# A change to a kernel

A Trainium2 kernel in raw Bass. Each change is traced through the code before it is run; then its result is given, and at the end why.

## The inputs

The reference program's inputs, by name, type and shape:

~~~text
L0_attn_x: float32 [2, 2048, 256]
L0_attn_W_in: float32 [256, 1024]
L0_attn_conv_w: float32 [4, 1, 512]
L0_attn_conv_b: float32 [512]
L0_attn_W_x: float32 [512, 96]
L0_attn_W_dt: float32 [64, 512]
L0_attn_b_dt: float32 [512]
L0_attn_A_log: float32 [512, 16]
L0_attn_D: float32 [512]
L0_attn_W_out: float32 [512, 256]
L0_ffn_gate_w: float32 [15, 256]
L0_ffn_fc1_w: float32 [15, 512, 256]
L0_ffn_fc1_b: float32 [15, 512]
L0_ffn_geglu_mult: float32 [15, 256]
L0_ffn_fc2_w: float32 [15, 256, 256]
L0_ffn_fc2_b: float32 [15, 256]
L0_ffn_s_fc1_w: float32 [1024, 256]
L0_ffn_s_fc1_b: float32 [1024]
L0_ffn_s_geglu_mult: float32 [512]
L0_ffn_s_fc2_w: float32 [256, 512]
L0_ffn_s_fc2_b: float32 [256]
~~~

## The kernel

This version passes the check below. Parts that the changes do not touch are left out, as marked.

~~~python
import concourse.bass as bass
from concourse import mybir
from contextlib import ExitStack
def mamba_moe_block(nc, x, w_in, conv_w, conv_b, w_x, w_dt, b_dt, a_log, d_skip, w_out, gate_w,
                    packs, fc2_b, ident_in, tri_in, prio_in, restart_in, tiles_in, rows_in, out):
    fp32 = mybir.dt.float32
    u32 = mybir.dt.uint32
    ALU = mybir.AluOpType
    ACT = mybir.ActivationFunctionType
    AX = mybir.AxisListType
    P = 128
    B, L, DM = x.shape
    KM = DM // P
# ... lines 14 to 25 left out
    E = gate_w.shape[2]
    TOPK = 3
    NF = 2
    F = NF * P
    W1, B1, W2, MU = 0, KM * 2 * F, KM * 2 * F + 2 * NF, KM * 2 * F + 2 * NF + NF * DM
    PACK = MU + NF
    ST = 256
    NST = ST // P
    NS = 2
    NG = N // NS
    DAR = 4
    SLOT_TILES = (TOPK * B * L + E * (ST - 1)) // ST
    TILES_IN = tiles_in.shape[1]
    MAXT = B * L // ST
    assert packs.shape[2] == PACK and packs.shape[0] == E + 2 and NC % 2 == 0
    assert SLOT_TILES <= TILES_IN
# ... lines 42 to 49 left out
    ROW = DM + 2
    RN, RW = DM, DM + 1
    NOWHERE = float(2 * B * L)
    ZR = ND * TC // ROW
    x_slots = dram("slot_inputs", [SLOT_TILES * ST, ROW])
    xsl = x_slots.rearrange("(g t p) d -> g p t d", p=P, t=NST)
    out_rows = out.rearrange("b l d -> (b l) d")
    ctx = ExitStack()
    with ctx:
        def sb(name, shape, dt=fp32):
            return ctx.enter_context(nc.sbuf_tensor(name, shape, dt))
# ... lines 61 to 66 left out
        rows_of = sb("rows_of", [P, NC * TOPK * NT + 2 * NST])
# ... lines 68 to 114 left out
        te = sb("te", [P, TILES_IN], u32)
        slot = sb("slot", [P, NC * TOPK * NT], u32)
# ... lines 117 to 122 left out
        combT = sb("combT", [E + 1, TC])
        state = sb("state", [P, ND * N])
        wp = [sb(f"wp{i}", [P, PACK]) for i in range(2)]
        w1 = [w[:, W1:B1].rearrange("p (k f) -> p k f", k=KM) for w in wp]
        w2 = [w[:, W2:MU].rearrange("p (k f) -> p k f", k=NF) for w in wp]
        act = sb("act", [P, ND, TC])
        gatedbuf = sb("gatedbuf", [P, ND * TC])
        gated = gatedbuf[:, :].rearrange("p (d t) -> p d t", d=ND)
        zero = gatedbuf[:, 0:ZR * ROW].rearrange("p (r d) -> p r d", d=ROW)
        moebuf = sb("moebuf", [P, 4 * NT * ROW])
        stage = [moebuf[:, i * NT * ROW:(i + 1) * NT * ROW].rearrange("p (t d) -> p t d", d=ROW) for i in range(4)]
        xs = [moebuf[:, i * NST * ROW:(i + 1) * NST * ROW].rearrange("p (t d) -> p t d", d=ROW) for i in range(2)]
        def expert(i, n):
# ... lines 136 to 143 stand in the diff
        dBu, yT = y[0:2], y[2:4]
        s_mark = sem("waits_taken")
        s_const0 = sem("routing_constants_loaded")
        s_const = sem("constants_loaded")
        s_am = sem("decay_exponentiated")
        s_init = sem("constants_set")
        s_made = sem("constants_made")
        s_xq = [sem(f"x_quarter_{i}") for i in range(4)]
        s_v = sem("vector_steps")
        s_bn = sem("row_statistics")
        s_var = sem("variance_ready")
        s_sd = sem("deviation_ready")
        s_xn = sem("xn_ready")
# ... lines 157 to 211 left out
        s_mw = [sem(f"expert_fc1_weights_{i}") for i in range(2)]
# ... lines 213 to 216 left out
        s_mTc = sem("slot_rowsT_copied")
        s_mf1 = sem("expert_gate_half_ready")
        s_mf2 = sem("expert_up_half_ready")
        s_mg = sem("expert_gelu_ready")
        s_ma = sem("expert_product_ready")
        s_m2 = sem("expert_fc2_ready")
        s_my = sem("slot_out_copied")
        s_mys = [sem(f"slot_out_scattered_{i}") for i in range(2)]
        s_row = sem("row_numbers_staged")
        s_iy = sem("output_rows_made")
        s_ow = sem("row_weights_taken")
        ROWS = SLOT_TILES * ST // P
# ... lines 229 to 232 left out
        NQ = NC * 2 * 2 * NG
# ... lines 234 to 244 left out
        before = {job: i for i, job in enumerate(side)}
        def after(*job):
            return before[job] + 1
        def at_least(eng, sem, count):
            if count > 0:
                eng.wait_ge(sem, count)
        def place(q):
            return q // 32, q % 32 // 16, q % 16 // 2, q % 32 // 16 * 2 + q % 2, q // 2
        FIRST, PERIOD = 69, 3
        SHARED, SPERIOD = 2, 8
        gate_bank = (fh[0], fh[1], fh[2], fh[0])
        up_bank = (fh[1], fh[2], fh[1], fh[0])
        out_bank = (fh[1], fh[2])
        up_turn = (0, 1, 3, 2)
        def tile_at(s, after_first):
            i, rest = divmod(s - after_first - FIRST, PERIOD)
            return i if rest == 0 and 0 <= i < SLOT_TILES else None
        def shared_at(s):
            c, step = divmod(s - SHARED, SPERIOD)
            return (c, step) if 0 <= c < NC else (None, None)
        UNITS = [(turn, k, j) for turn in range(2) for k in range(TOPK) for j in range(4)]
        SPREAD = range(4, 61)
        def side_jobs(q):
            r, (turn, step) = q % 32, divmod(q - SHARED, SPERIOD)
            n = {3: 1, 4: 1, 5: 2, 6: 2, 7: 1, 8: 1, 25: 1, 26: 1, 27: 2, 28: 2, 29: 1, 30: 1}.get(r, 0)
            n += 2 * (10 <= r < 16) + (r in (16, 17)) + (r in (0, 1) and q >= 32)
            return n + {0: turn > 0, 3: 1, 4: 2, 5: 1, 7: 1}.get(step, 0)
        fullest = sorted(SPREAD, key=lambda q: -side_jobs(q))[:len(UNITS) * NT - len(SPREAD)]
        blocks = [(q, n) for q in SPREAD for n in range(1 + (q in fullest))]
        spread_at = {q: [(*UNITS[i // NT], i % NT) for i, (p, _) in enumerate(blocks) if p == q] for q in SPREAD}
        unit_begins = {blocks[i * NT][0]: u for i, u in enumerate(UNITS)}
# ... lines 276 to 288 stand in the diff
            return sum(scatter_step(i, NST - 1) < q for i in range(SLOT_TILES))
        def by_tile(t):
            return t[:, :].rearrange("p (t e) -> p t e", e=E)
        def over_e(r):
            return r.unsqueeze(2).to_broadcast([P, TT, E])
        def plain(eng):
            eng.sem_inc(s_mark, 1)
        block = ctx.enter_context(nc.Block())
        @block.sync
        def _(sp):
            for t, src in ((ident, ident_in), (gw, gate_w)):
                sp.dma_start(t[(slice(None),) * len(t.shape)], src[(slice(None),) * len(t.shape)])\
                    .then_inc(s_const0, 16)
            for i in range(4):
                sp.dma_start(xall[:, i * 8 * DM:(i + 1) * 8 * DM].rearrange("p (t d) -> p t d", d=DM),
                             xf[:, i * 8:(i + 1) * 8, :]).then_inc(s_xq[i], 16)
            for t, src in ((tri, tri_in), (prio, prio_in), (restart, restart_in), (tiles, tiles_in), (rows_of, rows_in),
# ... lines 306 to 308 left out
                sp.dma_start(t[dims], src[dims]).then_inc(s_const, 16)
            for i in range(2):
                sp.dma_start(wp[i][:, :], packs[E + i]).then_inc(s_ws, 16)
            for c in range(NC):
                sp.wait_ge(s_xn, (c + 1) * NT)
                sp.dma_start(xn_dram[c], xall[:, c * NT * DM:(c + 1) * NT * DM]).then_inc(s_xrs[c // 2], 16)
            def load_x(c):
                at_least(sp, s_xst, c * 16)
                sp.dma_start(xa[:, 0, :, :], xc[c]).then_inc(s_xa, 16)
            def store_shared(c):
                sp.wait_ge(s_oc, 2 * c + 2)
                sp.dma_start(outc[c], xa[:, 0, :, :]).then_inc(s_xst, 16)
            def load_shared_xnT(c):
                if c > 2:
                    sp.wait_ge(s_f1, 8 * c)
                sp.wait_ge(s_xts[c % 2], (c // 2) * 16)
                sp.dma_start(xnTs[:, :, :], xnT_dram[c].rearrange("p (k t) -> p k t", k=KM)).then_inc(s_xsh, 16)
            def load_xnT(c):
                sp.wait_ge(s_sf, after("res", c - 2, 3))
                sp.dma_start(xnT[c % 2][:, :, :], xnT_dram[c].rearrange("p (k t) -> p k t", k=KM))\
                    .then_inc(s_xt[c % 2], 16)
            def load_stage(c):
                turn, j = c // 4, c % 4
                sp.wait_ge(s_xrs[c // 2], 32)
                at_least(sp, s_sc[j], turn * TOPK * NT * 16)
                sp.dma_start(stage[j][:, :, 0:DM], xn_dram[c].rearrange("p (t d) -> p t d", d=DM))\
                    .then_inc(s_st2[j], 16)
            def load_rows(i):
                if i < 2:
                    for j in range(4):
                        sp.wait_ge(s_sc[j], NC * TOPK * NT * 4)
                at_least(sp, s_mT, i - 1)
                at_least(sp, s_iy, i - 1)
                at_least(sp, s_ow, i - 1)
                sp.dma_start(xs[i % 2][:, :, :], xsl[i]).then_inc(s_mx[i % 2], 16)
            def load_fc1(i):
# ... lines 345 to 352 stand in the diff
                sp.dma_start(wp[i % 2][:, W2:PACK], weights[:, W2:PACK]).then_inc(s_mv[i % 2], 16)
            def store_bc(c):
                sp.wait_ge(s_sv, after("xp", c))
                sp.dma_start(bc_dram[c % 2].rearrange("s n t -> (s n) t"), xdb[R:XD, :]).then_inc(s_bcd, 16)
            def load_B(k):
                c, g = k // (2 * NG), k % NG
                at_least(sp, s_dBu, 4 * (k - 1))
                if k % (2 * NG) == 0:
                    sp.wait_ge(s_bcd, (c + 1) * 16)
                sp.dma_start(Bb[k % 2], bc_dram[c % 2, 0, g * NS:(g + 1) * NS, :].partition_broadcast(P))\
                    .then_inc(s_B[k % 2], 16)
            def load_C(k):
                c, g = k // (2 * NG), k % NG
                at_least(sp, s_hC, 2 * (k - 1))
                sp.dma_start(Cb[k % 2], bc_dram[c % 2, 1, g * NS:(g + 1) * NS, :].partition_broadcast(P))                    .then_inc(s_C[k % 2], 16)
# ... lines 368 to 370 left out
            store_bc(0)
            load_B(0)
            load_C(0)
            weights = None
            for s in range(NQ):
                c, r = s // 32, s % 32
                k = s // 2
                if s % 2 == 0:
                    if k + 1 < NQ // 2:
                        load_B(k + 1)
                        load_C(k + 1)
                if tile_at(s, -2) is not None:
# ... lines 383 to 392 stand in the diff
                turn, step = divmod(s - SHARED, SPERIOD)
                if step == 5 and 2 <= turn < NC - 1:
                    load_shared_xnT(turn + 1)
                if step == 1 and 1 <= turn <= NC:
                    store_shared(turn - 1)
                if step == 3 and 1 <= turn < NC:
                    load_x(turn)
                if s == 0:
                    load_shared_xnT(2)
                if s - 2 in unit_ends and unit_ends[s - 2][:2] == (0, TOPK - 1):
                    load_stage(4 + unit_ends[s - 2][2])
                if r == 20 and c + 2 < NC:
# ... lines 405 to 408 left out
        def _(pe):
# ... lines 410 to 418 left out
            def logits(c):
                pe.wait_ge(s_xnT, (c + 1) * KM)
                src = xnT[c] if c < 2 else xn_early[c % 2]
                for t in range(NT):
                    at = (c * NT + t) * E
                    for m in range(KM):
                        mm = pe.matmul(fh[2][:, at:at + E], src[:, m, t * P:(t + 1) * P], gw[:, m, :],
# ... lines 426 to 432 left out
            def shared_in(c, f, half):
# ... lines 434 to 450 left out
                ft = f % NF + (0 if half else NF)
                for m in range(KM):
                    mm = pe.matmul(bank[:, :], w1[f // NF][:, m, ft * P:(ft + 1) * P], src[:, m, :],
                                   start=(m == 0), stop=(m == KM - 1))
                mm.then_inc(s_f1, 1)
            def shared_out(c, half, t):
                pe.wait_ge(s_a, ND * c + ND)
                tok = (half * 2 + t) * P
                for f in range(ND):
                    mm = pe.matmul(out_bank[half][:, t * DM:(t + 1) * DM], act[:, f, tok:tok + P],
                                   w2[f // NF][:, f % NF, :], start=(f == 0), stop=(f == ND - 1))
# ... lines 462 to 515 left out
            def end_rows(half, tiles):
                if tiles[0] == 0:
                    if half == 0:
                        pe.wait_ge(s_mg, SLOT_TILES)
                    else:
                        pe.wait_ge(s_ma, SLOT_TILES)
                    pe.wait_ge(s_sv, after("back", NC - 1, 1))
                else:
                    pe.wait_ge(s_sv, after("back", NC - 1, 3))
                for t in range(2):
                    tok = (half * 2 + t) * P
                    rows = fh[1 + half][:, t * DM:(t + 1) * DM]
                    if tiles[0] == 0:
                        pe.matmul(rows, combT[:, tok:tok + P], b2[:, :], start=(t == 0), stop=False,
                                  skip_group_check=True)
                    for d in tiles:
                        mm = pe.matmul(rows, gated[:, d, tok:tok + P], wout[:, d, :], start=False,
                                       stop=(d == ND - 1), skip_group_check=True)
                if tiles[0]:
                    mm.then_inc(s_end, 1)
            def turn_rows(i):
                pe.wait_ge(s_mx[i % 2], (i // 2 + 1) * 16)
                at_least(pe, s_my, i - 1)
                pe.wait_ge(s_oc, 2 * NC)
                for t in range(NST):
                    for m in range(KM):
                        mm = pe.transpose(fh[0][:, m * ST + t * P:m * ST + (t + 1) * P],
                                          xs[i % 2][:, t, m * P:(m + 1) * P], ident[:, :])
                mm.then_inc(s_mT, 1)
            def expert_in(i, bank, first, done):
                for f in range(NF):
                    ft = first + f
                    for m in range(KM):
                        mm = pe.matmul(fh[bank][:, f * ST:(f + 1) * ST], w1[i % 2][:, m, ft * P:(ft + 1) * P],
                                       xsT[i % 2][:, m, :], start=(m == 0), stop=(m == KM - 1))
# ... lines 551 to 557 stand in the diff
            def expert_up(i):
                at_least(pe, s_ma, i)
                expert_in(i, 2, 0, s_mf2)
            def expert_out(i):
                pe.wait_ge(s_ma, i + 1)
                pe.wait_ge(s_mw2, i + 1)
                pe.wait_ge(s_mTc, min(i + 2, SLOT_TILES))
                for t in range(NST):
                    for f in range(NF):
                        mm = pe.matmul(fh[0][:, t * DM:(t + 1) * DM], eact[i % 2][:, f, t * P:(t + 1) * P],
                                       w2[i % 2][:, f, :], start=(f == 0), stop=(f == NF - 1))
                mm.then_inc(s_m2, 1)
            def skip_term(q):
                c, p, g, d, k = place(q)
                at_least(pe, s_yg, 2 * (q // 16) + q % 2 - 1)
                pe.wait_ge(s_u, c * ND + d + 1)
                for t in range(NT):
                    pe.matmul(yT[q % 2][:, t * P:(t + 1) * P], U[c % 2][:, d, t * P:(t + 1) * P], dskip[:, d, :],
                              start=(t == 0), stop=False, skip_group_check=True)
            def state_sum(q):
                if q % 16 < 2:
                    skip_term(q)
                if q + 1 < NQ:
# ... lines 581 to 606 left out
            for s in range(NQ):
# ... lines 608 to 640 left out
                elif r == 17:
                    gate_project(c, 2)
                elif r == 19:
                    turn_back(c, 0)
                elif r in (20, 21) and c + 1 < NC:
                    x_project(c + 1, r - 20)
                elif r == 22 and c + 1 < NC:
                    step_project(c + 1, 0)
                elif r == 23:
                    turn_back(c, 1)
                elif r == 24 and c + 1 < NC:
                    step_project(c + 1, 1)
                if step == 1:
# ... lines 654 to 665 stand in the diff
                    gate_project(c, 3)
            end_rows(0, (0, 1))
# ... lines 668 to 676 stand in the diff
                end_rows(half, (2, 3))
        @block.scalar
        def _(sa):
            sa.wait_ge(s_var, 1)
            sa.activation(dev[:, :], var[:, :], ACT.Sqrt).then_inc(s_sd, 1)
            def copy_xnT(c):
                sa.wait_ge(s_T, c + 1)
                if c >= 4:
                    sa.wait_ge(s_lgf, c - 1)
                    sa.wait_ge(s_xts[c % 2], (c // 2 - 1) * 16)
                dst = xnT[c] if c < 2 else xn_early[c % 2]
                for m in range(KM):
                    sa.activation(dst[:, m, :], y[2 * (c % 2) + m][:, :], ACT.Copy).then_inc(s_xnT, 1)
# ... lines 690 to 694 left out
            def take_inx(c, j):
# ... lines 696 to 703 left out
                sa.activation(U[c % 2][:, j, :], po[:, :], ACT.Identity, scale=cw[:, j, HALO:TAPS],
                              bias=cb[:, j:j + 1]).then_inc(s_sv, 1)
# ... lines 706 to 728 left out
            def softplus_split(c, d):
# ... lines 730 to 732 left out
                sa.activation(se[d % 2], po[:, :], ACT.Abs, bias=bdt[:, d:d + 1]).then_inc(s_ab, 1)
# ... lines 734 to 737 left out
                sa.activation(delta[:, d, :], po[:, :], ACT.Relu, bias=bdt[:, d:d + 1]).then_inc(s_sv, 1)
# ... lines 739 to 741 left out
            def softplus_sum(c, d):
# ... lines 743 to 746 left out
                sa.activation(sw[d % 2], se[d % 2], ACT.Identity, bias=1.0).then_inc(s_w, 1)
# ... lines 748 to 767 left out
            def copy_rowsT(i):
                sa.wait_ge(s_mT, i + 1)
                at_least(sa, s_mf2, i - 1)
                sa.activation(xsT[i % 2][:, :, :], fh[0][:, :].rearrange("p (k s) -> p k s", k=KM), ACT.Copy)\
                    .then_inc(s_mTc, 1)
            def scale_fc2(i):
                sa.wait_ge(s_mv[i % 2], (i // 2 + 1) * 16)
                for f in range(NF):
                    e = sa.activation(w2[i % 2][:, f, :], w2[i % 2][:, f, :], ACT.Copy,
                                      scale=wp[i % 2][:, MU + f:MU + f + 1])
                e.then_inc(s_mw2, 1)
            def gelu(i):
                sa.wait_ge(s_mf1, i + 1)
# ... lines 781 to 787 stand in the diff
                sa.wait_ge(s_m2, i + 1)
                at_least(sa, s_mys[i % 2], i // 2 * NST * 16)
                sa.wait_ge(s_ow, i + 1)
                for t in range(NST):
                    e = sa.activation(ys[i % 2][:, t, :], fh[0][:, t * DM:(t + 1) * DM], ACT.Copy,
                                      scale=ow[i % 4][:, t:t + 1])
                e.then_inc(s_my, 1)
            def take_row_weights(i):
                sa.wait_ge(s_mx[i % 2], (i // 2 + 1) * 16)
                at_least(sa, s_my, i - 3)
                sa.activation(ow[i % 4][:, :], xs[i % 2][:, :, RW], ACT.Copy).then_inc(s_ow, 1)
            def take_out(c, half):
# ... lines 800 to 803 left out
            def shared_gelu(c, f):
                sa.wait_ge(s_f1, 8 * c + f + 1)
                at_least(sa, s_o, 2 * c)
                sa.activation(act[:, f, :], gate_bank[f][:, :], ACT.Gelu,
                              bias=wp[f // NF][:, B1 + NF + f % NF:B1 + NF + f % NF + 1]).then_inc(s_g, 1)
            def number_rows(turn, k, j):
# ... lines 810 to 813 left out
                if k == 0:
                    sa.activation(stage[j][:, :, RN], rows_of[:, lo:lo + NT], ACT.Copy).then_inc(s_row, 1)
# ... lines 816 to 839 left out
            for q in range(LEAD):
                decay(q)
            for s in range(NQ):
                c, r = s // 32, s % 32
                if s + LEAD < NQ:
                    decay(s + LEAD)
                if s > 0 and (s - 1) // 32 % CPB != CPB - 1:
                    keep(s - 1)
                if s + 1 in unit_begins:
                    number_rows(*unit_begins[s + 1])
                sc, step = shared_at(s)
                if step == 1:
# ... lines 852 to 864 stand in the diff
                    softplus_split(c, 2)
                elif r == 1:
                    if c > 0:
                        take_back(c - 1, 2)
                    softplus_exp(c, 2)
                elif r == 2:
                    softplus_split(c, 3)
                    softplus_sum(c, 2)
                elif r == 3:
                    if c > 0:
                        take_back(c - 1, 3)
                    softplus_exp(c, 3)
# ... lines 877 to 908 left out
                    softplus_split(c + 1, 0)
                elif r == 23:
                    take_back(c, 1)
                    if c + 1 < NC:
                        softplus_exp(c + 1, 0)
                elif r == 24 and c + 1 < NC:
                    softplus_split(c + 1, 1)
                    softplus_sum(c + 1, 0)
                elif r == 25 and c + 1 < NC:
                    softplus_log(c + 1, 0)
                    softplus_exp(c + 1, 1)
                elif r == 26 and c + 1 < NC:
# ... lines 921 to 929 stand in the diff
            take_back(NC - 1, 3)
            for half in range(2):
                sa.wait_ge(s_end, half + 1)
                sa.wait_ge(s_pst, (NC - 1) * 16)
                sa.activation(xa[:, 1, 2 * half:2 * half + 2, :], fh[1 + half][:, :].rearrange("p (t d) -> p t d", d=DM),
                              ACT.Copy).then_inc(s_last, 1)
        @block.gpsimd
        def _(gp):
            gp.memset(gatedbuf[:, :], 0.0).then_inc(s_init, 1)
            gp.memset(ones[:, :], 1.0).then_inc(s_init, 1)
            gp.memset(one_e[:, :], 1.0).then_inc(s_init, 1)
            gp.memset(comb[:, :], 1.0).then_inc(s_init, 1)
            gp.wait_ge(s_init, 4)
            gp.memset(zero[:, :, RN], NOWHERE).then_inc(s_init, 1)
            for i in range(2):
                gp.wait_ge(s_xts[i], (NC // 2 - 1) * 16)
            gp.wait_ge(s_init, INIT)
            slots_by_p = x_slots.rearrange("(p r) d -> p r d", p=P)
            for lo, n in fills:
                gp.dma_start(slots_by_p[:, lo:lo + n, :], zero[:, 0:n, :]).then_inc(s_zf, 16)
            def spread(turn, k, j, t):
# ... lines 951 to 953 left out
                if t == 0:
                    if unit == 0:
                        gp.wait_ge(s_zf, len(fills) * 16)
                    if turn == 0:
                        gp.wait_ge(s_slot, k + 1)
                    gp.wait_ge(s_row, unit + 1 + (4 * turn + (j + 1 if k == 0 else 4)))
                gp.indirect_dma_start(x_slots[:, :], bass.IndirectOffsetOnAxis(slot[:, lo + t:lo + t + 1], 0),
                                      stage[j][:, t, :], None).then_inc(s_sc[j], 16)
            def read_out(q):
                c, p, g, d, k = place(q)
                if q % 2 == 0:
                    gp.wait_ge(s_C[k % 2], (k // 2 + 1) * 16)
                at_least(gp, s_ns, q - 2)
                quiet = q not in spread_at and q not in scatters and mamba_rows_at(q) is None
                gp.wait_ge(s_dBu, 2 * q + 4 - quiet)
                gp.tensor_tensor(hC[q % 3], h[q % 3], Cb[k % 2], ALU.mult).then_inc(s_hC, 1)
            def scatter(i, t):
                if t == 0:
                    gp.wait_ge(s_my, i + 1)
                    gp.wait_ge(s_iy, i + 1)
# ... lines 974 to 980 stand in the diff
                gp.wait_ge(s_sv, after("out", c, 1))
                gp.wait_ge(s_xst, (c + 1) * 16)
                for i in range(2):
                    at_least(gp, s_mys[i], (tiles_scattered + 1 - i) // 2 * NST * 16)
                gp.dma_start(outc[c], xa[:, 1, :, :], accum_op=ALU.add).then_inc(s_pst, 16)
            for q in range(NQ):
                gp.wait_ge(s_h, 2 * q + 2)
                if q + 1 < NQ:
                    read_out(q)
                for block in spread_at.get(q, ()):
                    spread(*block)
                if q in scatters:
                    scatter(*scatters[q])
                if mamba_rows_at(q) is not None:
                    add_mamba_rows(mamba_rows_at(q), scattered(q))
            for q in range(NQ, scatter_step(SLOT_TILES - 1, NST - 1) + 1):
                if q in scatters:
                    scatter(*scatters[q])
            for half in range(2):
                gp.wait_ge(s_last, half + 1)
                if half == 0:
                    for i in range(2):
                        gp.wait_ge(s_mys[i], (SLOT_TILES + 1 - i) // 2 * NST * 16)
                gp.dma_start(outc[NC - 1][:, 2 * half:2 * half + 2, :], xa[:, 1, 2 * half:2 * half + 2, :],
                             accum_op=ALU.add).then_inc(s_pst, 16)
            gp.wait_ge(s_pst, (NC + 1) * 16)
        @block.vector
        def _(dv):
# ... lines 1009 to 1021 left out
            def drive(q, i):
# ... lines 1023 to 1028 left out
                dv.tensor_tensor(dBu[i][:, :], du[:, d, :], Bb[k % 2][:, i, :], ALU.mult).then_inc(s_dBu, 1)
            def scan(q, i):
# ... lines 1031 to 1037 left out
                dv.tensor_tensor_scan(h[q % 3][:, i, :], dA[q % DAR][:, i, :], dBu[i][:, :],
                                      0.0 if first else state[:, at:at + 1], ALU.mult, ALU.add).then_inc(s_h, 1)
            def tap(c, j, k):
# ... lines 1041 to 1046 left out
                dv.scalar_tensor_tensor(out=U[c % 2][:, j, :], in0=xr[:, j, k:k + TC], scalar=cw[:, j, k:k + 1],
                                        in1=U[c % 2][:, j, :], op0=ALU.mult, op1=ALU.add).then_inc(s_tap, 1)
# ... lines 1049 to 1054 left out
            def rounding(c, d):
                dv.wait_ge(s_w, c * ND + d + 1)
                dv.scalar_tensor_tensor(out=se[d % 2], in0=sw[d % 2], scalar=-1.0, in1=se[d % 2], op0=ALU.add,
# ... lines 1058 to 1062 left out
            def add_log(c, d):
                dv.wait_ge(s_t2, c * ND + d + 1)
                dv.wait_ge(s_l, c * ND + d + 1)
                dv.tensor_tensor(delta[:, d, :], delta[:, d, :], du[:, d, :], ALU.add).then_inc(s_dl, 1)
            def make_du(c, d):
                dv.wait_ge(s_dl, c * ND + d + 1)
                dv.tensor_tensor(du[:, d, :], delta[:, d, :], U[c % 2][:, d, :], ALU.mult).then_inc(s_du, 1)
            def gate(c, d):
                p, at = d // 2, d % 2
                dv.wait_ge(s_ns, 32 * c + 16 * p + 14 + at + 1)
                dv.wait_ge(s_sv, after("res", c, 2 * p + 1))
                if c > 0 or p > 0:
                    dv.wait_ge(s_sf, after("back", c if p else c - 1, d - 2 if p else d + 2))
                dv.tensor_tensor(gT[:, at, :, :], sresT[:, :, at * P:(at + 1) * P],
# ... lines 1077 to 1084 stand in the diff
                dv.scalar_tensor_tensor(out=act[:, f, :], in0=up_bank[f][:, :],
                                        scalar=wp[f // NF][:, B1 + f % NF:B1 + f % NF + 1], in1=act[:, f, :],
                                        op0=ALU.add, op1=ALU.mult).then_inc(s_a, 1)
            def add_shared(c, half):
                dv.wait_ge(s_o, 2 * c + half + 1)
                dv.wait_ge(s_xa, (c + 1) * 16)
# ... lines 1091 to 1105 stand in the diff
                plain(dv)
                with dv.Fori(0, TT // 16) as t:
                    for k in range(4):
                        j = t * 4 + (i * (TT // 4) + k)
                        dv.bn_stats(st[:, bass.ds(j * 6, 6)], xall[:, bass.ds(j * DM, DM)]).then_inc(s_bn, 1)
            dv.wait_ge(s_bn, TT)
            s6 = st[:, :].rearrange("p (t k) -> p t k", k=6)
            m_even, v_even, m_odd, v_odd = (s6[:, :, k] for k in (1, 2, 4, 5))
            fr.chain(dv.tensor_tensor(ra[:, :], m_even, m_odd, ALU.subtract))
            fr.chain(dv.tensor_tensor(rb[:, :], ra[:, :], ra[:, :], ALU.mult))
            fr.chain(dv.tensor_scalar(rb[:, :], rb[:, :], 0.25, 1e-5, ALU.mult, ALU.add))
            fr.chain(dv.tensor_tensor(ra[:, :], v_even, v_odd, ALU.add))
            dv.scalar_tensor_tensor(out=var[:, :], in0=ra[:, :], scalar=1.0 / DM, in1=rb[:, :], op0=ALU.mult,
                                    op1=ALU.add).then_inc(s_var, 1)
            fr.chain(dv.tensor_tensor(mean[:, :], m_even, m_odd, ALU.add))
            fr.chain(dv.tensor_scalar(mean[:, :], mean[:, :], 0.5, None, ALU.mult))
# ... lines 1122 to 1124 left out
            with dv.Fori(0, TT // 4) as t:
                for k in range(4):
                    j = t * 4 + k
                    row = xall[:, bass.ds(j * DM, DM)]
                    dv.tensor_scalar(row, row, mean[:, bass.ds(j, 1)], rstd[:, bass.ds(j, 1)], ALU.subtract,
                                     ALU.mult).then_inc(s_xn, 1)
            dv.wait_ge(s_const, NCONST)
            tok_of = rows_of[:, 0:NC * TOPK * NT].rearrange("p (c k t) -> p k c t", k=TOPK, t=NT)
            for k in range(TOPK):
                fr.done(dv.tensor_scalar(tok_of[:, k], tok_of[:, k], float(-2 * ST - k * B * L), None, ALU.add))
            for d in range(ND):
                dv.tensor_scalar(dskip[:, d, :], ident[:, :], dsk[:, d:d + 1], None, ALU.mult).then_inc(s_made, 1)
            dv.wait_ge(s_ws, 32)
            def scale_w2(i, inc_sem):
                for f in range(NF):
                    m = dv.tensor_scalar(w2[i][:, f, :], w2[i][:, f, :], wp[i][:, MU + f:MU + f + 1], None, ALU.mult)
# ... lines 1141 to 1147 left out
            def choose(k):
# ... lines 1149 to 1151 left out
                fr.chain(dv.tensor_tensor(by_tile(eq), by_tile(eq), pr, ALU.mult))
                fr.chain(dv.tensor_reduce(rb[:, :], by_tile(eq), AX.X, ALU.max))
                fr.chain(dv.tensor_tensor(oh[k], by_tile(eq), over_e(rb[:, :]), ALU.is_equal))
                fr.chain(dv.scalar_tensor_tensor(out=tables[2], in0=tables[4 + k], scalar=-2.0,
                                                 in1=tables[2] if k else tables[0], op0=ALU.mult, op1=ALU.add))
# ... lines 1157 to 1163 left out
            fr.chain(dv.tensor_copy(tables[0], fh[2][:, 0:TT * E]))
# ... lines 1165 to 1168 left out
            fr.chain(dv.tensor_reduce(ra[:, :], lg, AX.X, ALU.add))
            fr.chain(dv.reciprocal(rb[:, :], ra[:, :]))
            fr.chain(dv.tensor_tensor(sc, lg, over_e(rb[:, :]), ALU.mult))
# ... lines 1172 to 1175 left out
            fr.chain(dv.tensor_tensor(ra[:, :], top[:, 0, :], top[:, 1, :], ALU.add))
            fr.chain(dv.tensor_tensor(ra[:, :], ra[:, :], top[:, 2, :], ALU.add))
            fr.chain(dv.tensor_scalar(ra[:, :], ra[:, :], 1e-20, None, ALU.add))
            fr.chain(dv.reciprocal(rb[:, :], ra[:, :]))
            wk4 = wk[:, :].rearrange("p (c k t) -> p k c t", k=TOPK, t=NT)
            for k in range(TOPK):
                fr.done(dv.tensor_tensor(wk4[:, k], top[:, k, :].rearrange("p (c t) -> p c t", t=NT),
                                         rb[:, :].rearrange("p (c t) -> p c t", t=NT), ALU.mult))
            fr.chain(dv.tensor_tensor(by_tile(eq), sc, mask, ALU.mult))
            fr.chain(dv.tensor_tensor(comb[:, :].rearrange("p (t e) -> p t e", e=E + 1)[:, :, 0:E], by_tile(eq),
                                      over_e(rb[:, :]), ALU.mult))
# ... lines 1187 to 1199 left out
            fr.chain(dv.tensor_tensor_scan(inc, restart[:, :], tot, 0.0, ALU.mult, ALU.add))
            fr.chain(dv.tensor_tensor(exc, inc, tot, ALU.subtract))
            n_e = inc.rearrange("p (e t) -> p e t", e=E)[:, :, TT - 1:TT]
            fr.chain(dv.tensor_scalar(tef[:, 0:MAXT], tiles[:, 0:MAXT], float(ST), None, ALU.mult))
# ... lines 1204 to 1208 left out
            fr.chain(dv.tensor_reduce(cnt[:, :], cmp, AX.X, ALU.add))
            fr.chain(dv.tensor_tensor_scan(incl[:, :], one_e[:, :], cnt[:, :], 0.0, ALU.mult, ALU.add))
            fr.chain(dv.tensor_tensor(base[:, :], incl[:, :], cnt[:, :], ALU.subtract))
            fr.chain(dv.tensor_scalar(base[:, :], base[:, :], float(ST), None, ALU.mult))
            fr.chain(dv.tensor_tensor(exc.rearrange("p (e t) -> p e t", e=E), exc.rearrange("p (e t) -> p e t", e=E),
                                      base[:, :].unsqueeze(2).to_broadcast([P, E, TT]), ALU.add))
            fr.chain(dv.tensor_tensor(by_tile(pos), exc.rearrange("p (e t) -> p t e", e=E),
                                      by_tile(pos), ALU.add))
            slot4 = slot[:, :].rearrange("p (c k t) -> p k c t", k=TOPK, t=NT)
            for k in range(TOPK):
                fr.chain(dv.tensor_tensor(by_tile(eq), by_tile(pos), oh[k], ALU.mult))
                fr.chain(dv.tensor_reduce(ra[:, :], by_tile(eq), AX.X, ALU.add))
# ... lines 1221 to 1225 left out
            fr.chain(dv.tensor_reduce(tef[:, :], big3, AX.X, ALU.add))
# ... lines 1227 to 1229 left out
            dv.tensor_scalar(am[:, :], am[:, :], -1.0, None, ALU.mult).then_inc(s_made, 1)
            for q in range(NQ):
# ... lines 1232 to 1236 left out
                if q + 1 == NQ:
                    dv.wait_ge(s_C[q // 2 % 2], (q // 4 + 1) * 16)
                    dv.wait_ge(s_h, 2 * NQ)
                    dv.wait_ge(s_ns, q - 2)
                    dv.tensor_tensor(hC[q % 3], h[q % 3], Cb[q // 2 % 2], ALU.mult).then_inc(s_hCl, 1)
                sc, step = shared_at(q)
                if step == 3:
                    shared_product(sc, 0)
                elif step == 4:
                    shared_product(sc, 1)
                    shared_product(sc, 3)
                elif step == 5:
                    shared_product(sc, 2)
                elif step == 7:
                    add_shared(sc, 0)
                done, at = divmod(q - SHARED, SPERIOD)
# ... lines 1253 to 1265 stand in the diff
                    corrected(c, 2)
                elif r == 5:
                    add_log(c, 2)
                    rounding(c, 3)
                elif r == 6:
                    make_du(c, 2)
                    corrected(c, 3)
                elif r == 7:
                    add_log(c, 3)
                elif r == 8:
                    make_du(c, 3)
                elif c + 1 < NC:
# ... lines 1278 to 1284 left out
                        keep_halo(c + 1)
                    elif r == 25:
                        rounding(c + 1, 0)
                    elif r == 26:
                        corrected(c + 1, 0)
                    elif r == 27:
                        add_log(c + 1, 0)
                        rounding(c + 1, 1)
                    elif r == 28:
                        make_du(c + 1, 0)
                        corrected(c + 1, 1)
                    elif r == 29:
# ... lines 1297 to 1305 stand in the diff
    import numpy as _np
    import concourse.bacc as _bacc
    from concourse import mybir as _mybir
    from concourse.bass_utils import run_bass_kernel_spmd as _run
    a = {k[3:]: _np.asarray(v) for k, v in inputs.items()}
    P = 128
    E = a["ffn_gate_w"].shape[0]
    DM = a["attn_x"].shape[2]
    F = a["ffn_fc2_w"].shape[2]
    FS = a["ffn_s_fc2_w"].shape[1]
    def parts(m):
        return _np.ascontiguousarray(_np.swapaxes(m.reshape(m.shape[0] // P, P, *m.shape[1:]), 0, 1))
# ... lines 1318 to 1322 left out
    mult = [m for m in a["ffn_geglu_mult"]]
    fc2 = [m for m in a["ffn_fc2_w"]]
    for lo in range(0, FS, F):
        fc1.append(_np.concatenate([half(s1, lo), half(s1, FS + lo)]))
        fc1_b.append(_np.concatenate([half(s1b, lo), half(s1b, FS + lo)]))
        mult.append(half(a["ffn_s_geglu_mult"], lo))
# ... lines 1329 to 1338 left out
    TOPK, NT, TRASH = 3, 4, 512
# ... lines 1340 to 1342 left out
    data = {
# ... lines 1344 to 1348 left out
        "packs": _np.stack([pack(*unit) for unit in zip(fc1, fc2, fc1_b, mult)]),
# ... lines 1350 to 1366 left out
~~~

## The check

Each version is built for the chip and then run in the instruction-level simulator with its race detector on. The run must end, and the outputs must be finite and agree with the reference within bounds. A version can fail by a data race, a semaphore race, a deadlock, NaN or inf, wrong values, a read of memory that it has not written, or a refusal by the build. The simulator fills memory that was never written with NaN and refuses most reads of bytes that still belong to an earlier tile.

## Change 1, to the kernel above

~~~diff
--- before.py
+++ after.py
@@ -136,8 +136,9 @@
             at = 2 * NST * ROW + i * 512
             return moebuf[:, at:at + 512].rearrange("p (n t) -> p n t", n=n)
         xsT, ys, eact = ([expert(2 * k + i, n) for i in range(2)] for k, n in enumerate((KM, NST, NF)))
-        iy = [sb(f"iy{i}", [P, NST], u32) for i in range(4)]
+        iy = [sb(f"iy{i}", [P, NST], u32) for i in range(6)]
         ow = [sb(f"ow{i}", [P, NST]) for i in range(4)]
+        eb = [sb(f"eb{i}", [P, 2 * NF]) for i in range(4)]
         y = [pb(f"y{i}") for i in range(4)]
         fh = [pb(f"fh{i}") for i in range(3)]
         po = pb("po")
@@ -276,13 +277,13 @@
         unit_ends = {blocks[i * NT + NT - 1][0]: u for i, u in enumerate(UNITS)}
         def mamba_rows_at(q):
             c, r = q // 32 - 1, q % 32
-            if c < 0 or r not in (9, 10, 11) or (q - FIRST) % PERIOD != 2:
+            if c < 0 or r not in (9, 10, 11) or (q - FIRST) % PERIOD != 1:
                 return None
             return c
         def mamba_rows_added(q):
             return sum(mamba_rows_at(s) is not None for s in range(min(q, NQ)))
         def scatter_step(i, t):
-            s = FIRST + PERIOD * i + 6
+            s = FIRST + PERIOD * i + 8
             return s + t + (mamba_rows_at(s - 1) is not None)
         scatters = {scatter_step(i, t): (i, t) for i in range(SLOT_TILES) for t in range(NST)}
         def scattered(q):
@@ -345,8 +346,10 @@
                 e = sp.value_load(te[0:1, i:i + 1], min_val=0, max_val=E - 1)
                 weights = packs[bass.ds(e, 1)].rearrange("a p w -> (a p) w")
                 sp.wait_ge(s_o, 2 * NC)
-                at_least(sp, s_ma, i - 1)
-                sp.dma_start(wp[i % 2][:, 0:W2], weights[:, 0:W2]).then_inc(s_mw[i % 2], 16)
+                at_least(sp, s_mf2, i - 1)
+                sp.dma_start(wp[i % 2][:, 0:B1], weights[:, 0:B1]).then_inc(s_mw[i % 2], 16)
+                at_least(sp, s_ma, i - 3)
+                sp.dma_start(eb[i % 4][:, :], weights[:, B1:W2]).then_inc(s_mw[i % 2], 16)
                 return weights
             def load_fc2(i, weights):
                 at_least(sp, s_m2, i - 1)
@@ -383,10 +386,10 @@
                     if tile_at(s, -2) == 0:
                         sp.wait_ge(s_rt, 1)
                     weights = load_fc1(tile_at(s, -2))
-                elif tile_at(s, -1) is not None:
-                    load_fc2(tile_at(s, -1), weights)
-                if tile_at(s, 2) is not None and tile_at(s, 2) + 2 < SLOT_TILES:
-                    load_rows(tile_at(s, 2) + 2)
+                elif tile_at(s, 0) is not None:
+                    load_fc2(tile_at(s, 0), weights)
+                if tile_at(s, 0) is not None and tile_at(s, 0) + 2 < SLOT_TILES:
+                    load_rows(tile_at(s, 0) + 2)
                 elif s == FIRST - 7:
                     load_rows(0)
                     load_rows(1)
@@ -551,7 +554,7 @@
                 mm.then_inc(done, 1)
             def expert_gate(i):
                 pe.wait_ge(s_mTc, i + 1)
-                pe.wait_ge(s_mw[i % 2], (i // 2 + 1) * 16)
+                pe.wait_ge(s_mw[i % 2], (i // 2 + 1) * 32)
                 pe.wait_ge(s_a, ND * NC)
                 at_least(pe, s_mg, i)
                 expert_in(i, 1, NF, s_mf1)
@@ -654,12 +657,12 @@
                     shared_in(sc, 3, 0)
                 if tile_at(s, 0) is not None:
                     expert_gate(tile_at(s, 0))
-                if tile_at(s, 4) is not None:
-                    expert_out(tile_at(s, 4))
+                if tile_at(s, -2) is not None:
+                    turn_rows(tile_at(s, -2))
                 if tile_at(s, 2) is not None:
                     expert_up(tile_at(s, 2))
-                if tile_at(s, -1) is not None:
-                    turn_rows(tile_at(s, -1))
+                if tile_at(s, 5) is not None:
+                    expert_out(tile_at(s, 5))
                 if r == 14:
                     gate_project(c, 1)
                 elif r == 18:
@@ -668,9 +671,9 @@
             state_sum(NQ - 2)
             end_rows(1, (0, 1))
             state_sum(NQ - 1)
-            for s in range(NQ, FIRST + PERIOD * (SLOT_TILES - 1) + 5):
-                if tile_at(s, 4) is not None:
-                    expert_out(tile_at(s, 4))
+            for s in range(NQ, FIRST + PERIOD * (SLOT_TILES - 1) + 6):
+                if tile_at(s, 5) is not None:
+                    expert_out(tile_at(s, 5))
             turn_back(NC - 1, 2)
             turn_back(NC - 1, 3)
             for half in range(2):
@@ -781,7 +784,7 @@
                 at_least(sa, s_m2, i - 1)
                 for f in range(NF):
                     e = sa.activation(eact[i % 2][:, f, :], fh[1][:, f * ST:(f + 1) * ST], ACT.Gelu,
-                                      bias=wp[i % 2][:, B1 + NF + f:B1 + NF + f + 1])
+                                      bias=eb[i % 4][:, NF + f:NF + f + 1])
                 e.then_inc(s_mg, 1)
                 exp_and_log()
             def copy_out(i):
@@ -852,13 +855,13 @@
                     for f in range(ND):
                         shared_gelu(sc, f)
                     exp_and_log()
-                if tile_at(s, 0) is not None:
-                    copy_rowsT(tile_at(s, 0))
-                    take_row_weights(tile_at(s, 0))
+                if tile_at(s, -1) is not None:
+                    copy_rowsT(tile_at(s, -1))
+                    take_row_weights(tile_at(s, -1))
                 if tile_at(s, 1) is not None:
                     gelu(tile_at(s, 1))
-                if tile_at(s, 5) is not None:
-                    copy_out(tile_at(s, 5))
+                if tile_at(s, 6) is not None:
+                    copy_out(tile_at(s, 6))
                 if tile_at(s, 2) is not None:
                     scale_fc2(tile_at(s, 2))
                 if r == 0:
@@ -921,9 +924,9 @@
                     softplus_sum(c + 1, 1)
                 elif r == 27 and c + 1 < NC:
                     softplus_log(c + 1, 1)
-            for s in range(NQ, FIRST + PERIOD * (SLOT_TILES - 1) + 6):
-                if tile_at(s, 5) is not None:
-                    copy_out(tile_at(s, 5))
+            for s in range(NQ, FIRST + PERIOD * (SLOT_TILES - 1) + 7):
+                if tile_at(s, 6) is not None:
+                    copy_out(tile_at(s, 6))
                 if tile_at(s, 2) is not None:
                     scale_fc2(tile_at(s, 2))
             take_back(NC - 1, 2)
@@ -974,7 +977,7 @@
                     gp.wait_ge(s_xst, NC * 16)
                     at_least(gp, s_mys[(i + 1) % 2], (i + 1) // 2 * NST * 16)
                     at_least(gp, s_pst, mamba_rows_added(scatter_step(i, 0)) * 16)
-                gp.indirect_dma_start(out_rows, bass.IndirectOffsetOnAxis(iy[i % 4][:, t:t + 1], 0),
+                gp.indirect_dma_start(out_rows, bass.IndirectOffsetOnAxis(iy[i % 6][:, t:t + 1], 0),
                                       ys[i % 2][:, t, :], None, bounds_check=B * L - 1, oob_is_err=False,
                                       compute_op=ALU.add).then_inc(s_mys[i % 2], 16)
             def add_mamba_rows(c, tiles_scattered):
@@ -1077,8 +1080,8 @@
                                  yT[at][:, :].rearrange("p (t d) -> p t d", t=NT), ALU.mult).then_inc(s_yg, 1)
             def output_rows(i):
                 dv.wait_ge(s_mx[i % 2], (i // 2 + 1) * 16)
-                at_least(dv, s_mys[i % 2], (i // 2 - 1) * NST * 16)
-                dv.tensor_copy(iy[i % 4][:, :], xs[i % 2][:, :, RN]).then_inc(s_iy, 1)
+                at_least(dv, s_mys[i % 2], (i // 2 - 2) * NST * 16)
+                dv.tensor_copy(iy[i % 6][:, :], xs[i % 2][:, :, RN]).then_inc(s_iy, 1)
             def shared_product(c, f):
                 dv.wait_ge(s_f1, 8 * c + ND + up_turn[f] + 1)
                 dv.wait_ge(s_g, ND * c + f + 1)
@@ -1091,15 +1094,15 @@
                 rows = xa[:, 0, 2 * half:2 * half + 2, :]
                 dv.tensor_tensor(rows, rows, out_bank[half][:, :].rearrange("p (t d) -> p t d", d=DM), ALU.add)\
                     .then_inc(s_oc, 1)
-            def expert_product(i):
-                dv.wait_ge(s_mf2, i + 1)
-                dv.wait_ge(s_mg, i + 1)
-                for f in range(NF):
-                    a = eact[i % 2][:, f, :]
-                    m = dv.scalar_tensor_tensor(out=a, in0=fh[2][:, f * ST:(f + 1) * ST],
-                                                scalar=wp[i % 2][:, B1 + f:B1 + f + 1], in1=a, op0=ALU.add,
-                                                op1=ALU.mult)
-                m.then_inc(s_ma, 1)
+            def expert_product(i, f):
+                if f == 0:
+                    dv.wait_ge(s_mf2, i + 1)
+                    dv.wait_ge(s_mg, i + 1)
+                a = eact[i % 2][:, f, :]
+                m = dv.scalar_tensor_tensor(out=a, in0=fh[2][:, f * ST:(f + 1) * ST], scalar=eb[i % 4][:, f:f + 1],
+                                            in1=a, op0=ALU.add, op1=ALU.mult)
+                if f == NF - 1:
+                    m.then_inc(s_ma, 1)
             dv.memset(xr[:, :, 0:HALO], 0.0).then_inc(s_halo, 1)
             for i in range(4):
                 dv.wait_ge(s_xq[i], 16)
@@ -1253,13 +1256,15 @@
                 if at == 0 and 1 <= done <= NC:
                     add_shared(done - 1, 1)
                 if tile_at(q, 3) is not None:
-                    expert_product(tile_at(q, 3))
+                    expert_product(tile_at(q, 3), 0)
+                elif tile_at(q, 4) is not None:
+                    expert_product(tile_at(q, 4), 1)
                 if r in (0, 1) and c > 0:
                     gate(c - 1, 2 + r)
                 elif r in (16, 17):
                     gate(c, r - 16)
-                if tile_at(q, 1) is not None:
-                    output_rows(tile_at(q, 1))
+                if tile_at(q, -1) is not None:
+                    output_rows(tile_at(q, -1))
                 if r == 3:
                     rounding(c, 2)
                 elif r == 4:
@@ -1297,9 +1302,9 @@
                         add_log(c + 1, 1)
                     elif r == 30:
                         make_du(c + 1, 1)
-            for s in range(NQ, FIRST + PERIOD * (SLOT_TILES - 1) + 4):
-                if tile_at(s, 3) is not None:
-                    expert_product(tile_at(s, 3))
+            for s in range(NQ, FIRST + PERIOD * (SLOT_TILES - 1) + 5):
+                if tile_at(s, 4) is not None:
+                    expert_product(tile_at(s, 4), 1)
             gate(NC - 1, 2)
             gate(NC - 1, 3)
 def kernel(**inputs):
~~~

### Trace

**Step 1. Inventory, in the diff's order.**
- `iy` goes from 4 to 6 buffers. New `eb` has 4 buffers `[P, 2*NF]`, that is 4 floats each.
- `mamba_rows_at` takes residue 1 in place of 2. `scatter_step` base goes from +6 to +8.
- `load_fc1`: two DMAs, `wp[..][:, 0:B1]` behind `s_mf2` and `eb[i % 4]` behind `s_ma`, both incrementing `s_mw[i % 2]`.
- SP loop: `load_fc2` moves from offset -1 to 0, `load_rows(i+2)` from 2 to 0.
- `expert_gate` waits for `(i // 2 + 1) * 32`.
- PE loop: `turn_rows` moves from -1 to -2, `expert_out` from 4 to 5 (bank fh[0] in both). The tail follows.
- `gelu` bias comes from `eb`.
- ACT loop: `copy_rowsT` and `take_row_weights` move from 0 to -1, `copy_out` from 5 to 6. The tail follows.
- Scatter and `output_rows` use `iy[i % 6]`, and the `s_mys` wait is loosened by one round.
- `expert_product` is split over offsets 3 and 4. `output_rows` moves from 1 to -1. The tail follows.

**Step 2. Buffers.** `iy` grows by 2 x 2 x 4 = 16 bytes per partition and `eb` adds 4 x 16 = 64 bytes. The growth is small and the total cannot be formed from the printed lines.

`eb` is SBUF fp32, legal as a `[P, 1]` bias on ScalarE and as a scalar on VectorE. The source `weights[:, B1:W2]` has 2*NF = 4 columns, because W2 - B1 = 2*NF, so the shapes match.

**Step 3. Is `eb` filled before `gelu` reads it, and does the shared semaphore count hold?** Tile 0 gives 16 + 16 on `s_mw[0]`, and the gate waits for 32. The Trainium skill's DMA page warns that two DMAs in flight on one semaphore confuse intermediate counts, but 32 is the full sum of both. Tile 2's DMAs are held by `at_least(sp, s_mf2, i - 1)`, that is s_mf2 >= 1, which follows gate 0 on PE. No later increment can fill the count early. `gelu(0)` waits `s_mf1 >= 1`, which PE signals after that wait. This closes.

**Step 4. Are the overwrites safe?** `wp[i % 2][:, 0:B1]` was read by gate and up of tile i-2, and s_mf2 >= i-1 covers both. `eb[i % 4]` was read by tile i-4, and `s_ma >= i - 3` means its product has finished, which itself waited for its gelu through `s_mg`. The f=0 half of the product carries no increment. It precedes f=1 on VectorE, whose queue the skill calls strict FIFO. Whether the detector takes f=0 as complete at f=1's increment rests on in-order completion, and the former code already had f=0 unsignalled before f=1. This stays a small residual risk.

**Step 5. `iy` reuse.** Tile 6 rewrites `iy[0]`, which scatter 0 read. The wait is `s_mys[0] >= (3 - 2) * 2 * 16 = 32`, both scatters of tile 0. Tile 7 and `s_mys[1]` go the same way. This closes.

**Step 6. New places on PE.** `tile_at(s, a) = i` means s = 69 + 3i + a. The new PE slots are:
- `turn_rows(i)`: 67 + 3i, so 67, 70, 73, 76.
- `expert_gate(i)`: 69 + 3i, so 69, 72, 75.
- `expert_up(i)`: 71 + 3i, so 71, 74.
- `expert_out(i)`: 74 + 3i, so 74, 77.

The old slots were `turn_rows(i)` at 68 + 3i (68, 71, 74) and `expert_out(i)` at 73 + 3i (73, 76). Formerly `expert_out(0)` at 73 came before `turn_rows(2)` at 74. Now `turn_rows(2)` at 73 comes before `expert_out(0)` at 74.

**Step 7. Does any wait inside `turn_rows` depend on that order?** The unchanged body says `at_least(pe, s_my, i - 1)`. For i = 0 and 1 the counts are -1 and 0, so no wait is issued. For i = 2 the count is 1, so PE issues `wait_ge(s_my, 1)` at s = 73. The printed increment of `s_my` is in `copy_out`: `e.then_inc(s_my, 1)`. `copy_out(0)` begins with `sa.wait_ge(s_m2, i + 1)`, that is s_m2 >= 1. `s_m2` is incremented by `expert_out`: `mm.then_inc(s_m2, 1)`. `expert_out(0)` is issued by PE at s = 74, later in the same instruction stream.

The cycle is: PE at 73 waits for s_my = 1; ACT's `copy_out(0)` at slot 75 waits for s_m2 = 1; PE's `expert_out(0)` at slot 74 stands behind PE's own wait. A wait on the sequencer holds everything issued after it, so nothing on PE can pass.

**Step 8. Does the case occur?** `xall` is loaded in four groups of 8 token tiles, so B*L = 32 * 128 = 4096, and SLOT_TILES = (3 * 4096 + 255E) // 256 is at least 48. Tile 2 exists. `spread` uses j in 0..3 over two turns of chunks, so NC = 8 and NQ = 256, and s = 73 lies inside the loop. Both conditions are plain `if`s, so `turn_rows(2)` is not skipped. The lines of the loop left out are not seen, but the diff shows the only calls of `expert_out` that moved, and its tail begins at NQ.

**Step 9. Can PE even reach 73?** `load_rows(0)` and `load_rows(1)` are at SP slot 62. `turn_rows(0)` at 67 waits for `s_oc >= 2*NC = 16`. The last `add_shared(7, 1)` is at q = 2 + 64 = 66, so this is met. `copy_rowsT(0)` at ACT 68 and `expert_gate(0)` at 69 with fc1 loaded at SP 67 follow. `turn_rows(1)` at 70 needs `s_mx[1]` only, with no guard that copy 0 has left fh[0]. It follows `expert_gate(0)` at 69, which waited s_mTc >= 1, so the bank is free. Then `turn_rows(2)` at 73 needs `s_mx[0] >= 32` from `load_rows(2)` at SP 69, which waits s_mT, s_iy and s_ow >= 1, from slots 67, 68 and 68. All are met. PE therefore arrives and stops at s_my.

**Step 10. Remaining places.** `load_fc2(i)` at 69 + 3i needs `expert_out(i-2)` at 68 + 3i, which is consistent by itself. Scatter for tile i begins at 77 + 3i, after `copy_out` at 75 + 3i. The mamba residue 1 against scatter residues 2 and 0 avoids a collision. A further oddity is that `expert_out(i)` waits only for `s_mTc >= i + 2` while `turn_rows(i+2)` would already be in fh[0]. That overwrite is never reached, because the wait on `s_my` stops PE first.

**Step 11. Weighing.** The PE/ACT cycle at slot 73 is certain on every schedule and precedes any overwrite of fh[0]. No earlier race was found in the printed lines. The forecast is a hang: PE waits for ever on `slot_out_copied`, with ACT, VectorE and the rest stalling behind it.

Verdict before the run: it deadlocks (chance of passing: 3 in 100).

### Result

The version deadlocked.

~~~text
DeadlockException: Deadlock detected!
simulate(): machine quiescent with 5 timeline(s) still parked — deadlock:
  Core 0: PE waits for ACT, ACT waits for PE.
  The program has branches, so an instruction said to be still to come may never run.
  Core 0: PE is stuck at I-4173 (EventSemaphore, just before kernel.py:545): slot_out_copied (Sem197) is 0 and must be >= 1. ACT I-9159 (Activation, kernel.py:795) would add 1, but comes 14 instructions after I-9138, where ACT is stuck; 61 more instructions would add to it.
  Core 0: ACT is stuck at I-9138 (EventSemaphore, just before kernel.py:774): slot_rows_transposed (Sem190) is 2 and must be >= 3. PE I-4177 (Matmult, kernel.py:545) would add 1, but comes 4 instructions after I-4173, where PE is stuck; 59 more instructions would add to it.
  Core 0: SP is stuck at I-19549 (FusedRegOps, just before kernel.py:356): expert_fc2_ready (Sem196) is 0 and must be >= 1. PE I-4201 (Matmult, kernel.py:570) would add 1, but comes 23 instructions after I-4173, where PE is stuck; 61 more instructions would add to it.
  Core 0: DVE is stuck at I-16009 (EventSemaphore, just before kernel.py:1102): expert_up_half_ready (Sem193) is 1 and must be >= 2. PE I-4194 (Matmult, kernel.py:552) would add 1, but comes 18 instructions after I-4173, where PE is stuck; 60 more instructions would add to it.
  ... the rest is left out
~~~

## Trying a fix

Step 7 found it: PE, in `turn_rows(2)`, needs `slot_out_copied` >= 1 while `expert_out(0)` stands behind it; ACT needs `slot_rows_transposed` >= 3. The waits on `fh[0]` must follow its new order: turn i after out i-3, out i after turn i+2 and copied out i-1.

~~~diff
--- before.py
+++ after.py
@@ -539,5 +539,5 @@
             def turn_rows(i):
                 pe.wait_ge(s_mx[i % 2], (i // 2 + 1) * 16)
-                at_least(pe, s_my, i - 1)
+                at_least(pe, s_my, i - 2)
                 pe.wait_ge(s_oc, 2 * NC)
                 for t in range(NST):
@@ -565,5 +565,6 @@
                 pe.wait_ge(s_ma, i + 1)
                 pe.wait_ge(s_mw2, i + 1)
-                pe.wait_ge(s_mTc, min(i + 2, SLOT_TILES))
+                at_least(pe, s_my, i)
+                pe.wait_ge(s_mTc, min(i + 3, SLOT_TILES))
                 for t in range(NST):
                     for f in range(NF):
~~~

`turn_rows(3)` at 76 now needs `copy_out(0)` at 75, and `expert_out(0)` at 74 needs `copy_rowsT(2)`, first among ACT's tile jobs at 74, fed by PE at 73: no cycle. In the last two tiles no `turn_rows` separates successive `expert_out` calls, so `s_my >= i` guards the bank. No space is added. The risk is left-out waits, or a fault behind the hang in the split product or moved scatters. Chance of passing: 84 in 100.

The patched version passed the check.

The run confirms that the hang is gone and that no race or wrong value shows; the patched version was not run on a chip. It cures the fault and keeps every move of the change. `at_least(pe, s_my, i)` adds order in the last two tiles; before them `turn_rows(i + 2)` has already waited for that count. The three waits were tested together, so none is proven alone. No further printed place needs mending.

## Why change 1 failed

A wait cannot be met by work queued behind it on its own engine. The rule comes from the code and the message. A chip would hang too, since the Trainium skill's page on debugging hangs lists unsatisfiable semaphore waits as a cause (not run).

Before the change, `expert_out(i)` at 73 + 3i preceded `turn_rows(i + 2)`, so `i - 1` was sound; at the end `scale_fc2(61)`, behind `copy_out(60)` on ACT, guarded the bank through `s_mw2`.

The trace in hindsight. Step 7 decided it, on the order found in step 6.

Step 7 misplaces ACT: "ACT's `copy_out(0)` at slot 75 waits for s_m2 = 1". ACT stops one slot earlier, at 74, in `copy_rowsT(2)`, waiting for `s_mT` >= 3 with the value 2. The dependency through `copy_out(0)` is real, but ACT never reaches it.

The first result settles step 9's question: PE reaches `turn_rows(2)`, with two `turn_rows` calls signalled. Step 10's oddity, `s_mTc >= i + 2` with `turn_rows(i+2)` already in `fh[0]`, is a real second fault in the failing text, hidden by the hang. The patched version waits for `i + 3`. The trace missed the last tiles, where two `expert_out` calls follow each other in `fh[0]` and the moved `copy_out` no longer precedes the `scale_fc2` that the later call waits for.

Step 10's scatter slots leave out the shift in `scatter_step`: tile 10, behind the Mamba rows at 106, begins at 108 and not at 107, and takes residues 0 and 1. The conclusion that no slot collides still holds.

Step 4's residual doubt about the split product did not show in the passing run. Step 8 gave at least 48 tiles; the message's counts imply 62.

To carry over. When a software-pipelined stage moves to another slot, recompute every tile-indexed wait on each bank or buffer that it shares against the new issue order, the last tiles included. Check that each awaited increment does not depend on work queued later on the waiting engine.
